# A change to a kernel

A Trainium2 kernel in Tile. Each change is traced through the code before it is run; then its result is given, and at the end why.

## The inputs

From the reference program:

~~~python
kernel_name = 'mk_gnn_preln_d1_gnn_r8_08bc4e'
_drawn_inputs = setup_inputs
def setup_inputs(seed: int=0):
    np.random.seed(seed)
    _w = jnp.asarray
    def _rec_inputs():
        import jax
        import jax.numpy as jnp
        _gk = jax.random.key(seed)
        x = -0.0003713 + 1 * jax.random.normal(jax.random.fold_in(_gk, 1), (12500, 128), jnp.float32)
        _s = jax.random.randint(jax.random.fold_in(_gk, 2), (200000,), 0, 12500, jnp.int32)
        _d = jax.random.randint(jax.random.fold_in(_gk, 3), (200000,), 0, 12500, jnp.int32)
        _loop = jnp.arange(12500, dtype=jnp.int32)
        src = jnp.concatenate([_s, _d, _loop])
        dst = jnp.concatenate([_d, _s, _loop])
        _o = jnp.argsort(dst, stable=True)
        src = src[_o]
        dst = dst[_o]
        edge_attr_48 = -4.21973e-05 + 0.999841 * jax.random.normal(jax.random.fold_in(_gk, 12), (412500, 48), jnp.float32)
        return (x, src, dst, edge_attr_48)
    x, src, dst, edge_attr_48 = _rec_inputs()
    def _L0_gnn_setup():
        import jax, jax.numpy as jnp
        import numpy as np
        N_NODES = 12500
        N_EDGES = 200000
        NODE_DIM = 128
        EDGE_DIM = 48
        GLOBAL_DIM = 64
        N_GRAPHS = 64
        HIDDEN = 256
        key = jax.random.key(seed)
        ks = jax.random.split(key, 9)
        nodes = jax.random.normal(ks[0], (N_NODES, NODE_DIM), dtype=jnp.float32)
        edges = jax.random.normal(ks[1], (N_EDGES, EDGE_DIM), dtype=jnp.float32)
        edge_index = jax.random.randint(ks[2], (2, N_EDGES), 0, N_NODES, dtype=jnp.int64)
        batch = jnp.sort(jax.random.randint(ks[3], (N_NODES,), 0, N_GRAPHS, dtype=jnp.int64))
        graph_globals = jax.random.normal(ks[4], (N_GRAPHS, GLOBAL_DIM), dtype=jnp.float32)
        in_dim = NODE_DIM + EDGE_DIM + GLOBAL_DIM
        s1 = 1.0 / np.sqrt(in_dim)
        s2 = 1.0 / np.sqrt(HIDDEN)
        W1 = jax.random.uniform(ks[5], (in_dim, HIDDEN), minval=-s1, maxval=s1, dtype=jnp.float32)
        b1 = jax.random.uniform(ks[6], (HIDDEN,), minval=-s1, maxval=s1, dtype=jnp.float32)
        W2 = jax.random.uniform(ks[7], (HIDDEN, NODE_DIM), minval=-s2, maxval=s2, dtype=jnp.float32)
        b2 = jax.random.uniform(ks[8], (NODE_DIM,), minval=-s2, maxval=s2, dtype=jnp.float32)
        return {'nodes': nodes, 'edges': edges, 'edge_index': edge_index, 'batch': batch, 'graph_globals': graph_globals, 'W1': W1, 'b1': b1, 'W2': W2, 'b2': b2}
    _L0_gnn_all = _L0_gnn_setup()
    _L0_gnn_in = {k: v for k, v in _L0_gnn_all.items() if k in ('graph_globals', 'W1', 'b1', 'W2', 'b2')}
    del _L0_gnn_all
    return {'x': x, 'src': src, 'dst': dst, 'edge_attr_48': edge_attr_48, 'L0_gnn_graph_globals': _L0_gnn_in['graph_globals'], 'L0_gnn_W1': _L0_gnn_in['W1'], 'L0_gnn_b1': _L0_gnn_in['b1'], 'L0_gnn_W2': _L0_gnn_in['W2'], 'L0_gnn_b2': _L0_gnn_in['b2']}
def setup_inputs(seed=0):
    import zlib
    import numpy as np
    out = dict(_drawn_inputs(seed))
    spreads = {}
    factors = {'L0_gnn_b1': 4.149}
    for name, (base, spread) in spreads.items():
        noise = np.random.default_rng([zlib.crc32(name.encode()), seed]).standard_normal(out[name].shape)
        drawn = base * np.exp(spread * noise) if base else spread * noise
        out[name] = jnp.asarray(drawn.astype(out[name].dtype))
    for name, factor in factors.items():
        out[name] = (out[name] * factor).astype(out[name].dtype)
    return out
~~~

## The kernel

This version passes the check below. Parts that the changes do not touch are left out, as marked.

~~~python
from contextlib import ExitStack
from itertools import groupby
import concourse.bass as bass
import concourse.tile as tile
from concourse import mybir
from concourse.bass import ds
from concourse._compat import with_exitstack
from concourse.masks import make_identity
F32 = mybir.dt.float32
I32 = mybir.dt.int32
AF = mybir.ActivationFunctionType
OP = mybir.AluOpType
AX = mybir.AxisListType
ET = mybir.EngineType
PSUM = bass.MemoryType.PSUM
P = 128
EPS = 1e-5
T = 6
CE = P * T
CG = 4
GE = CG * CE
GI = 11
IE = GI * GE
IN = 1024
BN = 512
R = 4
RZ = 2
DF = 3
GSTEP = 93
BACK = 46
WIN = 186
V = 28
ROW = 320
LEAD = 24
NV = 32
SLOTS = [(1, 6), (2, 7), (3, 8), (4, 9), (5,), (10, 11)]
NS = len(SLOTS)
HI = 64
def pieces(g):
    a = GSTEP * g - BACK if g < GI else IN - BACK
    out = []
    for bank, lo, hi in ((0, 0, BN), (1, BN, 2 * BN), (0, 2 * BN, 3 * BN)):
        s, e = max(a, lo), min(a + WIN, hi)
        if s < e:
            out.append((bank, s - lo, s - a, e - s))
    return out
class Flow:
    def __init__(self, nc, tc):
        self.nc, self.tc = nc, tc
        self.of = {"PE": nc.tensor, "ACT": nc.scalar, "DVE": nc.vector, "POOL": nc.gpsimd, "SP": nc.sync}
        self.seq = []
        self.at = None
    def op(self, eng, name, reads, writes, emit, dma=False):
        self.seq.append(dict(eng=eng, name=name, r=tuple(reads), w=tuple(writes), emit=emit, dma=dma, it=self.at))
    def chain(self, eng, name, reads, writes, *fns):
        for n, fn in enumerate(fns):
            self.op(eng, f"{name}.{n}", reads, writes, lambda i, fn=fn: [fn()])
    def order(self, loop):
        lo, hi = loop
        writer, readers, count = {}, {}, {}
        domain = lambda o: "D:" + o["name"] if o["dma"] else o["eng"]
        knows = {e: {} for e in self.of}
        self.body, self.ahead = {}, {e: {} for e in self.of}
        self.first = {}
        for n, o in enumerate(self.seq):
            o["n"] = n
            count[o["name"]] = count.get(o["name"], 0) + 1
            o["count"] = count[o["name"]]
            self.first.setdefault(o["name"], o)
        inside = lambda o: o["it"] is not None and lo <= o["it"] <= hi
        names = {o["name"] for o in self.seq if inside(o)}
        before = None
        for o in self.seq:
            e, known = o["eng"], knows[o["eng"]]
            def learn(d):
                for k, v in d["knew"].items():
                    known[k] = max(known.get(k, -1), v)
                known[domain(d)] = max(known.get(domain(d), -1), d["n"])
# ... lines 79 to 86 left out
            if inside(o):
                for name, back in self.body.get(o["name"], []):
                    for d in self.at_name(name, o["it"] - back):
                        learn(d)
            for n in sorted(deps, reverse=True):
                d = deps[n]
                if known.get(domain(d), -1) >= d["n"]:
                    continue
                if domain(d) == e == domain(o) == "PE":
                    continue
                if not inside(o):
                    o["waits"].append(d)
                elif d["name"] in names:
                    self.body.setdefault(o["name"], []).append((d["name"], o["it"] - d["it"]))
                else:
                    self.ahead[e][d["name"]] = max(self.ahead[e].get(d["name"], 0), d["count"])
                learn(d)
            if domain(o) == e:
                o["knew"] = dict(known)
            else:
                o["knew"] = dict(known)
            for k in o["w"]:
                writer[k] = o
# ... lines 110 to 113 left out
        waited = {d["name"] for o in self.seq for d in o["waits"]}
        waited |= {n for w in self.body.values() for n, _ in w} | {n for w in self.ahead.values() for n in w}
        made, self.sem, self.rank = {}, {}, {}
        for o in self.seq:
            n = o["name"]
            if n not in waited:
                continue
            key = n if n in names or o["dma"] else o["eng"]
            if key not in made:
                made[key] = [self.tc.alloc_semaphore(key.replace(".", "_")), 0]
            self.sem[n] = made[key][0]
            made[key][1] += 1
            self.rank[n, o["count"]] = made[key][1]
        self.extra = {n: 0 for n in waited}
        self.at_lo = {o["name"]: o["count"] for o in self.seq if o["it"] == lo}
        for w in self.body.values():
            for n, back in w:
                self.extra[n] = max(self.extra[n], 1 - (self.at_lo[n] - back))
    def at_name(self, name, it):
        if not hasattr(self, "index"):
            self.index = {}
        if len(self.index) == 0:
            for o in self.seq:
                self.index.setdefault((o["name"], o["it"]), []).append(o)
        return [o for o in self.index.get((name, it), []) if "knew" in o]
    def unit(self, name):
        return 16 if self.first[name]["dma"] else 1
    def prepare(self, eng):
        for n, k in sorted(self.extra.items()):
            if k and self.first[n]["eng"] == eng:
                self.of[eng].sem_inc(self.sem[n], k * self.unit(n))
    def emit(self, o, waits, i):
        eng = self.of[o["eng"]]
        for s, v in waits[1:]:
            eng.wait_ge(s, v)
        made = o["emit"](i)
        if waits:
            made[0]._wait_ge(*waits[0])
        if o["name"] in self.sem:
            made[-1].then_inc(self.sem[o["name"]], self.unit(o["name"]))
    def value(self, d):
        return (self.rank[d["name"], d["count"]] + self.extra[d["name"]]) * self.unit(d["name"])
    def straight(self, some):
        for o in some:
            self.emit(o, [(self.sem[d["name"]], self.value(d)) for d in o["waits"]], o["it"])
    def run(self):
        lo, hi = self.loop
        nc = self.nc
        start = [o for o in self.seq if o["it"] is None or o["it"] < lo]
        body = [o for o in self.seq if o["it"] == lo]
        end = [o for o in self.seq if o["it"] is not None and o["it"] > hi]
        for e in self.of:
            self.prepare(e)
        self.straight([o for o in start if o["eng"] != "PE"])
        regs = {}
        for o in body:
            for n, back in self.body.get(o["name"], []):
                u = self.unit(n)
                key = (o["eng"], u, (self.at_lo[n] - lo - back + self.extra[n]) * u)
                if key not in regs:
                    r = self.of[o["eng"]].alloc_register(f"w_{o['eng']}_{len(regs)}")
                    self.of[o["eng"]].reg_mov(r, key[2] + lo * u)
                    regs[key] = r
        def ahead(e):
            for n, c in sorted(self.ahead[e].items()):
                self.of[e].wait_ge(self.sem[n], (self.rank[n, c] + self.extra[n]) * self.unit(n))
        def repeat(o, i):
            waits = []
            for n, back in self.body.get(o["name"], []):
                u = self.unit(n)
                waits.append((self.sem[n], regs[(o["eng"], u, (self.at_lo[n] - lo - back + self.extra[n]) * u)]))
            self.emit(o, waits, i)
        def count(e):
            for (f, u, _), r in regs.items():
                if e == f:
                    self.of[e].reg_add(r, r, u)
        others = [e for e in self.of if e != "PE"]
        for e in others:
            ahead(e)
        every = {o["name"] for o in self.seq if o["it"] == hi}
        with nc.Fori(lo, hi + 1, 1, engines=[self.of[e].engine for e in others]) as i:
            for e in others:
                mine = [o for o in body if o["eng"] == e]
                for always, some in groupby(mine, lambda o: o["name"] in every):
                    with ExitStack() as last:
                        if not always:
                            last.enter_context(self.of[e].If(i < hi))
                        for o in some:
                            repeat(o, i)
            for e in others:
                count(e)
        own = [o for o in body if o["eng"] == "PE"]
        cut = [o["name"] for o in own].index(self.mark)
        with nc.Fori(0, hi - lo + 2, 1, engines=[nc.tensor.engine]) as j:
            with nc.tensor.If(j > 0):
                for o in own[cut:]:
                    repeat(o, None)
                count("PE")
            with nc.tensor.If(j < 1):
                self.straight([o for o in start if o["eng"] == "PE"])
                ahead("PE")
            with nc.tensor.If(j < hi - lo + 1):
                for o in own[:cut]:
                    repeat(o, None)
        self.straight(end)
def general(tc, x, dst, edge_attr, graph_globals, W1, b1, W2, b2, out):
    nc = tc.nc
    N, D = x.shape
    E, DE = edge_attr.shape
    G = graph_globals.shape[1]
    H = W1.shape[1]
    NCH = -(-E // CE)
    NFULL = E // CE
    TAIL = E - NFULL * CE
    TP = TAIL // T
    NB = -(-NCH // P)
    NH = H // P
    WA = 64
    with tc.tile_pool(name="any", bufs=1) as ap, tc.tile_pool(name="ps_any", bufs=1, space=PSUM) as pp:
        ident = ap.tile([P, P], F32, name="g_ident")
        make_identity(nc, ident)
        iota = ap.tile([P, WA], F32, name="g_iota")
        nc.gpsimd.iota(iota, pattern=[[1, WA]], base=0, channel_multiplier=0, allow_small_or_imprecise_dtypes=True)
        eps = ap.tile([P, 1], F32, name="g_eps")
        nc.vector.memset(eps, EPS)
        aggT = ap.tile([DE, N + WA], F32, name="g_agg")
        nc.vector.memset(aggT, 0.0)
        rel = ap.tile([P, NCH, T], F32, name="g_rel")
        lo_row = ap.tile([1, NB * P], I32, name="g_lo")
        hi_row = ap.tile([1, NB * P], I32, name="g_hi")
        for b in range(NB):
            rows = min(P, NCH - b * P)
            full = min(P, NFULL - b * P)
            di = ap.tile([P, CE], I32, name="g_di")
            nc.sync.dma_start(di[:full], dst[b * P * CE:(b * P + full) * CE].rearrange("(c e) -> c e", e=CE))
            if full < rows:
                n = CE // TAIL
                with nc.allow_non_contiguous_dma(reason="one row"):
                    nc.sync.dma_start(
                        di[full:rows, :n * TAIL].rearrange("a (n e) -> a n e", e=TAIL),
                        dst[None, None, E - TAIL:E].to_broadcast([1, n, TAIL]))
                    nc.sync.dma_start(di[full:rows, n * TAIL:], dst[None, E - TAIL:E - TAIL + CE - n * TAIL])
            df = ap.tile([P, CE], F32, name="g_df")
            nc.vector.tensor_copy(df[:rows], di[:rows])
            sp = ap.tile([P, 2], F32, name="g_sp")
# ... lines 259 to 262 left out
            for s, row in ((0, lo_row), (1, hi_row)):
                pr = pp.tile([1, P], F32, name="g_pr")
                nc.tensor.transpose(pr[:, :rows], sp[:rows, s:s + 1], ident[:rows, :rows])
                nc.vector.tensor_copy(row[:, b * P:b * P + rows], pr[:, :rows])
            dv = df.rearrange("c (p t) -> c t p", t=T)
            for t in range(T):
                pt = pp.tile([P, P], F32, name="g_pt")
                nc.tensor.transpose(pt[:, :rows], dv[:rows, t, :], ident[:rows, :rows])
                nc.scalar.copy(rel[:, b * P:b * P + rows, t], pt[:, :rows])
        def windows(ev, rv, c):
            lo, hi = [nc.values_load(row[0:1, c], min_val=0, max_val=N - 1,
                                     skip_runtime_bounds_check_because="clamped to 0..N-1 on the chip")
                      for row in (lo_row, hi_row)]
            r = ap.tile([P, T], F32, name="g_r")
            nc.vector.tensor_scalar(r, rv, float(WA), None, OP.add)
            with tc.For_i(lo, hi + 1, WA) as at:
                at = nc.s_assert_within(at, 0, N - 1, skip_runtime_bounds_check_because="at most hi")
                nc.vector.tensor_scalar(r, r, float(-WA), None, OP.add)
                oh = ap.tile([P, T, WA], F32, name="g_oh")
                nc.vector.tensor_tensor(oh, iota[:, None, :].to_broadcast([P, T, WA]),
                                        r[:, :, None].to_broadcast([P, T, WA]), OP.is_equal)
                ps = pp.tile([DE, WA], F32, name="g_ps")
                for t in range(T):
                    nc.tensor.matmul(ps, ev[:, t * DE:(t + 1) * DE], oh[:, t, :], start=(t == 0), stop=(t == T - 1))
                nc.vector.tensor_tensor(aggT[:, ds(at, WA)], aggT[:, ds(at, WA)], ps, OP.add)
        with tc.For_i(0, NFULL, 1) as c:
            e = ap.tile([P, T * DE], F32, name="g_e")
            nc.sync.dma_start(e, edge_attr[ds(c * CE, CE)].rearrange("(p t) d -> p (t d)", t=T))
            windows(e, rel[:, ds(c, 1), :].rearrange("p c t -> p (c t)"), ds(c, 1))
        if TAIL:
            e = ap.tile([P, T * DE], F32, name="g_e")
# ... lines 294 to 296 left out
        w1h = ap.tile([D, H], F32, name="g_w1h")
        w1a = ap.tile([DE, H], F32, name="g_w1a")
        w1u = ap.tile([G, H], F32, name="g_w1u")
        w2 = ap.tile([P, NH, D], F32, name="g_w2")
        b1_sb = ap.tile([P, NH], F32, name="g_b1")
        u = ap.tile([G, 1], F32, name="g_u")
        b2_sb = ap.tile([P, D], F32, name="g_b2")
        bias = ap.tile([P, NH], F32, name="g_bias")
        nc.sync.dma_start(w1h, W1[0:D])
        nc.sync.dma_start(w1a, W1[D:D + DE])
        nc.sync.dma_start(w1u, W1[D + DE:D + DE + G])
        nc.sync.dma_start(w2, W2.rearrange("(a p) d -> p a d", p=P))
        with nc.allow_non_contiguous_dma(reason="a few hundred numbers, once"):
            nc.sync.dma_start(b1_sb, b1.rearrange("(a p) -> p a", p=P))
            nc.sync.dma_start(u, graph_globals[0:1].rearrange("a g -> g a"))
        nc.sync.dma_start(b2_sb, b2[None, :].to_broadcast([P, D]))
        pb = pp.tile([P, NH], F32, name="g_pb")
        for a in range(NH):
            nc.tensor.matmul(pb[:, a:a + 1], w1u[:, a * P:(a + 1) * P], u, start=True, stop=True)
        nc.vector.tensor_tensor(bias, pb, b1_sb, OP.add)
        def rows_of(v, a, m):
            return (v[a:a + m] if isinstance(a, int) else v[ds(a, m)])
        def mlp(a, m):
            xt = ap.tile([P, D], F32, name="g_x")
            nc.sync.dma_start(xt[:m], rows_of(x, a, m))
            st = ap.tile([P, 6], F32, name="g_st")
            mv = ap.tile([P, 2], F32, name="g_mv")
            nc.vector.bn_stats(st[:m], xt[:m])
            nc.vector.bn_aggr(mv[:m], st[:m])
            sc = ap.tile([P, 1], F32, name="g_sc")
            sh = ap.tile([P, 1], F32, name="g_sh")
# ... lines 328 to 330 left out
            xn = ap.tile([P, D], F32, name="g_xn")
            nc.scalar.activation(xn[:m], xt[:m], AF.Relu, bias=sh[:m], scale=sc[:m])
            pt = pp.tile([P, P], F32, name="g_pt")
            nc.tensor.transpose(pt[:, :m], xn[:m], ident[:m, :m])
            hT = ap.tile([P, P], F32, name="g_hT")
            nc.scalar.copy(hT[:, :m], pt[:, :m])
            ag = ap.tile([DE, P], F32, name="g_ag")
            av = aggT[:, a:a + m] if isinstance(a, int) else aggT[:, ds(a, m)]
            nc.vector.tensor_scalar(ag[:, :m], av, 0.0, None, OP.add)
            hid = ap.tile([P, NH, P], F32, name="g_hid")
            for k in range(NH):
                ph = pp.tile([P, P], F32, name="g_ph")
                nc.tensor.matmul(ph[:, :m], w1h[:, k * P:(k + 1) * P], hT[:, :m], start=True, stop=False)
                nc.tensor.matmul(ph[:, :m], w1a[:, k * P:(k + 1) * P], ag[:, :m], start=False, stop=True)
                nc.scalar.activation(hid[:, k, :m], ph[:, :m], AF.Relu, bias=bias[:, k:k + 1])
            po = pp.tile([P, D], F32, name="g_po")
            for k in range(NH):
                nc.tensor.matmul(po[:m], hid[:, k, :m], w2[:, k], start=(k == 0), stop=(k == NH - 1))
            ot = ap.tile([P, D], F32, name="g_ot")
            nc.vector.tensor_tensor(ot[:m], po[:m], xt[:m], OP.add)
            nc.vector.tensor_tensor(ot[:m], ot[:m], b2_sb[:m], OP.add)
            nc.sync.dma_start(rows_of(out, a, m), ot[:m])
        whole = N // P * P
        with tc.For_i(0, whole, P) as a:
            mlp(a, P)
        if whole < N:
# ... lines 357 to 370 left out
):
    nc = tc.nc
    N, D = x.shape
    E, DE = edge_attr.shape
    G = graph_globals.shape[1]
    H = W1.shape[1]
    NH = H // P
    NIT = E // IE
    NCH = -(-E // CE)
    NFULL = E // CE
    TAIL = E - NFULL * CE
    TP = TAIL // T
    NG = -(-NCH // CG)
    NB = -(-NCH // P)
    RC = NCH - (NIT * GI + 1) * CG
    RN = N - NIT * IN
# ... lines 387 to 389 left out
    flag = ctx.enter_context(tc.tile_pool(name="flag", bufs=1))
    bad = flag.tile([1, 1], I32)
    sbufs = ExitStack()
    const = sbufs.enter_context(tc.tile_pool(name="const", bufs=1))
    psum = sbufs.enter_context(tc.tile_pool(name="psum", bufs=1, space=PSUM))
    def bank(name):
        return psum.tile([P, BN], F32, name=name)
    S = [bank("s0"), bank("s1")]
    agg = [bank("ax"), bank("ay")]
    pt = bank("pt")
    ph = [bank("ph0"), bank("ph1")]
    po = bank("po")
    lead = const.tile([P, LEAD], F32)
    wide = [const.tile([P, len(p) * CG, ROW], F32, name=f"e{s}") for s, p in enumerate(SLOTS)]
    e = [w[:, :, :T * DE] for w in wide]
    rel = const.tile([P, ((NIT + 1) * GI + 1) * q], F32)
    off = const.tile([P, (NIT + 1) * GI + 1], F32)
    worst = const.tile([P, 3], F32)
    far = const.tile([P, 1], F32)
    farm = const.tile([P, 1], F32)
    rel_i = const.tile([P, GI, q], F32)
    off_i = const.tile([P, GI], F32)
    oh = [const.tile([P, len(p) * q, V], F32, name=f"oh{s}") for s, p in enumerate(SLOTS)]
    pl = [const.tile([P, len(p), WIN], F32, name=f"pl{s}") for s, p in enumerate(SLOTS)]
    ss = [const.tile([P, len(p), DE], F32, name=f"ss{s}") for s, p in enumerate(SLOTS)]
    two = (("a", R), ("b", R), ("r", RZ))
    RR = [r for _, r in two]
    xt = [const.tile([P, r, D], F32, name=f"x{k}") for k, r in two]
    xb = [const.tile([P, r, D], F32, name=f"xb{k}") for k, r in two]
    xn = [const.tile([P, r, D], F32, name=f"xn{k}") for k, r in two]
    hT = [const.tile([P, r, P], F32, name=f"ht{k}") for k, r in two]
    ag = [const.tile([P, r, P], F32, name=f"ag{k}") for k, r in (("s", R), ("r", RZ))]
    hid = [const.tile([P, NH, r, P], F32, name=f"hid{k}") for k, r in two]
    ot = [const.tile([P, r, D], F32, name=f"ot{k}") for k, r in two]
    st = [const.tile([P, r, 6], F32, name=f"st{k}") for k, r in two]
    sm = [const.tile([P, 4, r], F32, name=f"sm{k}") for k, r in two]
    sc = [const.tile([P, r], F32, name=f"sc{k}") for k, r in two]
    sh = [const.tile([P, r], F32, name=f"sh{k}") for k, r in two]
    hold = [const.tile([P, max(NIT - 1, n) * R * D], F32, name=f"hold{k}") for k, n in (("a", -(-(NB + DF) * CE // (R * D))), ("b", 0))]
    ssr = const.tile([P, 2, DE], F32)
    w1h = const.tile([D, H], F32)
    w1a = const.tile([P, H], F32)
    w1u = const.tile([G, H], F32)
    w2 = const.tile([P, NH, D], F32)
    b1_sb = const.tile([P, NH], F32)
    u = const.tile([G, 1], F32)
    b2_sb = const.tile([P, D], F32)
    bias = const.tile([P, NH], F32)
    ident = const.tile([P, P], F32)
    iota_v = const.tile([P, V], F32)
    iota_w = const.tile([P, WIN], F32)
    eps = const.tile([P, 1], F32)
    zero = const.tile([P, 1], F32)
    base = const.tile([P, NIT + 1, GI], F32)
    nmod_i = const.tile([P, 1], I32)
    nmod = const.tile([P, 1], F32)
    m4 = const.tile([P, P // CG], F32)
    a4 = const.tile([P, CG], F32)
    aq = const.tile([P, CG, NV], F32)
    di = [hold[0][:, b * CE:(b + 1) * CE].bitcast(I32) for b in range(NB)]
    df = [hold[0][:, (NB + k) * CE:(NB + k + 1) * CE] for k in range(DF)]
    fc = [const.tile([P, 1], F32, name=f"fc{k}") for k in range(NB)]
    mf = [const.tile([P, P // CG], F32, name=f"mf{k}") for k in range(NB)]
    vv = const.tile([P, NB * P // CG], F32)
    wcol = const.tile([P, 1], F32)
    wmax = const.tile([1, 1], F32)
    f = Flow(nc, tc)
    op = f.op
    A, B, Z = 0, 1, 2
    def dma(eng, name, reads, writes, dst_ap, src_ap):
        def emit(i):
            with nc.allow_non_contiguous_dma(reason="small pieces"):
                return [f.of[eng].dma_start(dst_ap(i) if callable(dst_ap) else dst_ap, src_ap(i) if callable(src_ap) else src_ap)]
        op(eng, name, reads, writes, emit, dma=True)
    def load_dst(b):
        rows = min(P, NCH - b * P)
        full = min(P, NFULL - b * P)
        d = di[b]
        k = f"di{b}"
        dma("SP", f"ld{b}", [], [k], d[:full], dst[b * P * CE:(b * P + full) * CE].rearrange("(c e) -> c e", e=CE))
        if full < rows:
            n = CE // TAIL
            dma("SP", f"ld{b}r", [], [k + "r"], d[full:rows, :n * TAIL].rearrange("a (n e) -> a n e", e=TAIL),
                dst[None, None, E - TAIL:E].to_broadcast([1, n, TAIL]))
            dma("SP", f"ld{b}s", [], [k + "s"], d[full:rows, n * TAIL:], dst[None, E - TAIL:E - TAIL + CE - n * TAIL])
    def span(ap, i, a, n):
        return ap[ds(a(i), n)] if not isinstance(i, int) else ap[a(i):a(i) + n]
    def load_e(s, j, only=None):
        for k, g in enumerate(SLOTS[s]):
            if only not in (None, k):
                continue
            dma("SP", f"le{s}.{k}", [], [f"e{s}.{k}"], e[s][:, k * CG:(k + 1) * CG],
                lambda i, g=g: span(edge_attr, i, lambda i: (i + j) % NIT * IE + g * GE, GE).rearrange("(c p t) d -> p c (t d)", p=P, t=T))
    FULL = NFULL - (NIT * GI + 1) * CG
    def load_rest():
        at = (NIT * GI + 1) * GE
        dma("SP", "lez", [], ["e0.0", "e0.1"], e[0][:, :FULL], edge_attr[at:at + FULL * CE].rearrange("(c p t) d -> p c (t d)", p=P, t=T))
        dma("SP", "lezt", [], ["e0.1", "ezt"], e[0][:TP, FULL], edge_attr[E - TAIL:E].rearrange("(p t) d -> p (t d)", t=T))
    def rows_of(ap, i, a, m, r):
        return span(ap, i, a, m * r).rearrange("(p r) d -> p (r d)", r=r)
    def load_x(k, a, m=P, eng="ACT"):
        r = RR[k]
        dv = xt[k].rearrange("p r d -> p (r d)")
        q = m - m % 16
        dma(eng, f"lx{k}", [], [f"x{k}"], dv[:q], lambda i: rows_of(x, i, a, q, r))
        if q < m:
            dma(eng, f"lx{k}t", [], [f"x{k}t"], dv[q:m], lambda i: rows_of(x, i, lambda i: a(i) + q * r, m - q, r))
    def store(k, a, m=P, eng="SP"):
        r = RR[k]
        dv = ot[k].rearrange("p r d -> p (r d)")
        q = m - m % 16
        dma(eng, f"so{k}", [f"ot{k}"], [], lambda i: rows_of(out, i, a, q, r), dv[:q])
        if q < m:
            dma(eng, f"so{k}t", [f"ot{k}"], [], lambda i: rows_of(out, i, lambda i: a(i) + q * r, m - q, r), dv[q:m])
    flat = base.rearrange("p i g -> p (i g)")
    def dst_shape(b):
        rows = min(P, NCH - b * P)
        return rows, min(P // CG, NG - b * P // CG), b * P // CG
    def dst_1(b):
        rows, n, g0 = dst_shape(b)
        d = di[b]
        k = f"di{b}"
        src = [k] + ([k + "r", k + "s"] if b == NB - 1 else [])
        op("DVE", f"fc{b}", src, [f"fc{b}"], lambda i: [nc.vector.tensor_copy(fc[b][:rows], d[:rows, 0:1])])
        k = b % DF
        op("DVE", f"df{b}", src + [f"fc{b}"], [f"df{k}"], lambda i: [
            nc.vector.tensor_scalar(df[k][:rows], d[:rows], fc[b][:rows], (V - 1) / 2, OP.subtract, OP.subtract)])
        op("DVE", f"mf{b}", [f"fc{b}", "m4"], [f"mf{b}"], lambda i: [nc.vector.tensor_scalar(mf[b][:rows], m4[:rows], fc[b][:rows], None, OP.mult)])
    def dst_2(b):
        rows, n, g0 = dst_shape(b)
        ob, ok = (ph[1], "PH1") if b else (S[0][:, P:], "S0")
        op("PE", f"of{b}", [f"mf{b}", "aq"], [ok], lambda i: [
            nc.tensor.matmul(ob[:, g0:g0 + n], aq[:rows].rearrange("c k n -> c (k n)"), mf[b][:rows, :n], start=True, stop=True, skip_group_check=True)])
        dv = df[b % DF].rearrange("c (p t) -> c t p", t=T)
        rv = rel[:, b * P * T:(b * P + rows) * T].rearrange("p (c t) -> p t c", t=T)
        for t0 in range(0, T, 3):
            key, bk = (("PT", pt), ("PH0", ph[0]), ("PO", po))[(2 * b + t0 // 3) % 3]
            pv = bk[:, :3 * P].rearrange("p (t c) -> p t c", t=3)
            op("PE", f"td{b}.{t0}", [f"df{b % DF}", "ident"], [key],
               lambda i, t0=t0, pv=pv: [nc.tensor.transpose(pv[:, t, :rows], dv[:rows, t0 + t, :], ident[:rows, :rows]) for t in range(3)])
            op("ACT", f"cd{b}.{t0}", [key], [f"rel{b}.{t0}"], lambda i, t0=t0, pv=pv: [nc.scalar.copy(rv[:, t0:t0 + 3], pv[:, :, :rows])])
    def dst_3(bk, key, some):
        g0 = some[0] * (P // CG)
        n = min(NG, (some[-1] + 1) * (P // CG)) - g0
        vs = [f"vv{b}" for b in some]
        op("DVE", f"vv{some[0]}", [key, "base"], vs, lambda i: [
            nc.vector.tensor_tensor(vv[:, g0:g0 + n], bk[:, g0:g0 + n], flat[:, g0:g0 + n], OP.subtract)])
        op("DVE", f"of{some[0]}x", vs + ["nmod"], [f"off{b}" for b in some], lambda i: [
            nc.vector.tensor_scalar(off[:, g0:g0 + n], vv[:, g0:g0 + n], nmod, (WIN - V) / 2, OP.add, OP.add)])
    def farthest():
        op("DVE", "fa", ["rel_i"], ["far"], lambda i: [nc.vector.tensor_reduce(
            far, rel_i.rearrange("p g t -> p (g t)"), AX.X, OP.max, apply_absolute_value=True)])
        op("DVE", "fm", ["far"], ["farm"], lambda i: [nc.vector.tensor_tensor(farm, farm, far, OP.max)])
    def verdict_0():
        v0 = NG - 1
        live = NV * (NCH - v0 * CG)
        vs = [f"vv{b}" for b in range(NB)]
        op("DVE", "w0", vs, ["worst1"], lambda i: [nc.vector.tensor_reduce(worst[:, 0:1], vv[:, :v0], AX.X, OP.max, apply_absolute_value=True)])
        op("DVE", "w1", vs, ["worst2"], lambda i: [nc.vector.tensor_reduce(worst[:live, 1:2], vv[:live, v0:NG], AX.X, OP.max, apply_absolute_value=True)])
        f.chain("DVE", "w2", ["worst1", "worst2"], ["worst"],
            lambda: nc.vector.tensor_reduce(worst[:, 2:3], worst[:, 0:2], AX.X, OP.max),
            lambda: nc.vector.tensor_scalar(worst[:, 2:3], worst[:, 2:3], -(WIN - V) / 2, None, OP.add))
    def verdict_1():
        farthest()
        f.chain("DVE", "wc", ["worst", "farm"], ["wcol"],
            lambda: nc.vector.tensor_scalar(wcol, farm, -(V - 1) / 2, None, OP.add),
            lambda: nc.vector.tensor_tensor(wcol, wcol, worst[:, 2:3], OP.max))
    def verdict_2():
        op("PE", "wt", ["wcol", "ident"], ["S1"], lambda i: [nc.tensor.transpose(S[1][:1, 3 * P:], wcol, ident)])
        f.chain("DVE", "wm", ["S1"], ["wmax", "bad"],
            lambda: nc.vector.tensor_reduce(wmax, S[1][:1, 3 * P:], AX.X, OP.max),
            lambda: nc.vector.tensor_scalar(bad, wmax, 0.0, 1.0, OP.max, OP.min))
    def cols(ap, i, a, n):
        return ap[:, ds(a(i), n)] if not isinstance(i, int) else ap[:, a(i):a(i) + n]
    def fetch(j):
        it = (f.at or 0) + j
        g0, g1 = it * GI + 1, min(NG, (it + 1) * GI + 1)
        m = GI * CG
        blocks = [b for b in range(NB) if b * P < g1 * CG and (b + 1) * P > g0 * CG]
        rv = rel_i.rearrange("p g t -> p (g t)")
        op("DVE", "fr", ["relz"] + [f"rel{b}.{t0}" for b in blocks for t0 in (0, 3)], ["rel_i"], lambda i: [nc.vector.tensor_scalar(
            rv, cols(rel, i, lambda i: ((i + j) * GI + 1) * q, m * T), 0.0, None, OP.add)])
    def fetch_off(j):
        it = (f.at or 0) + j
        g0, g1 = it * GI + 1, min(NG, (it + 1) * GI + 1)
        blocks = [b for b in range(NB) if b * P < g1 * CG and (b + 1) * P > g0 * CG]
        op("DVE", "fo", ["offz"] + [f"off{b}" for b in blocks], ["off_i"], lambda i: [nc.vector.tensor_scalar(
            off_i, cols(off, i, lambda i: (i + j) * GI + 1, GI), 0.0, None, OP.add)])
    def onehot(name, o, reads, r):
        k, n = r.shape[1], r.shape[2]
        ov = o.rearrange("p (k n) v -> p k n v", k=k)
        op("DVE", f"oh{name}", reads + ["iota_v"], [f"oh{name}"], lambda i: [nc.vector.tensor_tensor(
            ov, iota_v[:, None, None, :].to_broadcast([P, k, n, V]), r[:, :, :, None].to_broadcast([P, k, n, V]), OP.is_equal)])
    def windows(name, out, reads, o):
        op("DVE", f"pl{name}", reads + ["iota_w"], [f"pl{name}"], lambda i: [
            nc.vector.tensor_scalar(out[:, j], iota_w, o[j], None, OP.is_equal) for j in range(len(o))])
    def onehots(s):
        g = SLOTS[s]
        onehot(s, oh[s], ["rel_i"], rel_i[:, g[0] - 1:g[0]] if len(g) == 1 else rel_i[:, g[0] - 1:g[1]:g[1] - g[0]])
    def places(s):
        windows(s, pl[s], ["off_i"], [off_i[:, v - 1:v] for v in SLOTS[s]])
    def add_up(name, k, o, ev, sv, reads, n):
        m = -(-n // CG)
        op("PE", f"su{name}", [f"oh{name}"] + reads, [f"S{k}"], lambda i: [
            nc.tensor.matmul(
                S[k][NV * c:NV * c + V, j * DE:(j + 1) * DE], o[:, (j * CG + c) * T + t], ev[:, j * CG + c, t * DE:(t + 1) * DE],
                start=(t == 0), stop=(t == T - 1), skip_group_check=True)
            for j in range(m) for t in range(T) for c in range(min(CG, n - j * CG))])
        op("ACT", f"ss{name}", [f"S{k}"], [f"ss{name}"], lambda i: [nc.scalar.copy(sv.rearrange("p j d -> p (j d)"), S[k][:, :m * DE])])
    def sums(s):
        m = len(SLOTS[s])
        add_up(s, s % 2, oh[s], e[s], ss[s], [f"e{s}.{j}" for j in range(m)], m * CG)
    def place(s, fresh=(), part=None):
# ... lines 603 to 605 left out
        seen = set()
        def emit(i):
            seen.clear()
            out = []
            for _, j, bk, at, frm, w in todo:
                h = HI * bk
                out.append(nc.tensor.matmul(agg[bk][h:h + DE, at:at + w], sv[:, j], pv[:, j, frm:frm + w],
                                            start=bk in fresh and bk not in seen, stop=True, skip_group_check=True))
                seen.add(bk)
            return out
        op("PE", f"pc{s}" + ("" if part is None else f".{part}"), [f"ss{s}", f"pl{s}"], [f"bk{b}" for b in sorted({v[2] for v in todo})], emit)
    def stats(k, m=P):
        op("DVE", f"st{k}", [f"x{k}", f"x{k}t"], [f"st{k}"], lambda i: [nc.vector.bn_stats(st[k][:m, r], xt[k][:m, r]) for r in range(RR[k])])
    def variance(k, m=P):
        s = sm[k][:m]
        op("DVE", f"sm{k}.0", [f"st{k}"], [f"sm{k}a"], lambda i: [
            nc.vector.tensor_tensor(s[:, 0:2], st[k][:m, :, 1:3].rearrange("p r c -> p c r"), st[k][:m, :, 4:6].rearrange("p r c -> p c r"), OP.add)])
        op("DVE", f"sm{k}.1", [f"st{k}"], [f"sm{k}b"], lambda i: [
            nc.vector.tensor_tensor(s[:, 2], st[k][:m, :, 1], st[k][:m, :, 4], OP.subtract)])
        f.chain("DVE", f"sm{k}.2", [f"sm{k}a"], [f"sm{k}b"],
            lambda: nc.vector.tensor_tensor(s[:, 2], s[:, 2], s[:, 2], OP.mult),
            lambda: nc.vector.scalar_tensor_tensor(s[:, 3], s[:, 2], D / 4.0, s[:, 1], OP.mult, OP.add))
        op("ACT", f"sq{k}", [f"sm{k}b", "eps"], [f"sc{k}"], lambda i: [nc.scalar.activation(sc[k][:m], s[:, 3], AF.Sqrt, bias=eps[:m], scale=1.0 / D)])
    def shift(k, m=P):
        s = sm[k][:m]
        f.chain("DVE", f"sh{k}", [f"sm{k}a"], [f"sc{k}", f"sh{k}"],
            lambda: nc.vector.reciprocal(sc[k][:m], sc[k][:m]),
            lambda: nc.vector.scalar_tensor_tensor(sh[k][:m], s[:, 0], -0.5, sc[k][:m], OP.mult, OP.mult))
    def norm(k, m=P):
        op("ACT", f"xn{k}", [f"x{k}", f"x{k}t", f"sc{k}", f"sh{k}"], [f"xn{k}"], lambda i: [
            nc.scalar.activation(xn[k][:m, r], xt[k][:m, r], AF.Relu, bias=sh[k][:m, r:r + 1], scale=sc[k][:m, r:r + 1]) for r in range(RR[k])])
    def add_b(k, m=P):
        op("POOL", f"xb{k}", [f"x{k}", f"x{k}t", "b2"], [f"xb{k}"], lambda i: [
            nc.gpsimd.tensor_tensor(xb[k][:m], xt[k][:m], b2_sb[:m, None, :].to_broadcast([m, RR[k], D]), OP.add)])
    def turn(k, m=P, bk=None, key="PT", eng="ACT"):
        pv = (pt if bk is None else bk)[:, :RR[k] * P].rearrange("p (r c) -> p r c", r=RR[k])
        copy = nc.scalar.copy if eng == "ACT" else nc.vector.tensor_copy
        op("PE", f"tu{k}", [f"xn{k}", "ident"], [key], lambda i: [nc.tensor.transpose(pv[:, r, :m], xn[k][:m, r], ident[:m, :m]) for r in range(RR[k])])
        op(eng, f"hT{k}", [key], [f"hT{k}"], lambda i: [copy(hT[k][:, :, :m], pv[:, :, :m])])
    def sums_out(k, m=P):
        h, r = HI * (k % 2), RR[k]
        op("ACT", f"ag{k}", [f"bk{k % 2}"], [f"ag{k}"], lambda i: [
            nc.scalar.copy(ag[k // 2][h:h + DE, :, :m], agg[k % 2][h:h + DE, :m * r].rearrange("p (c r) -> p r c", r=r))])
    def layer_x(name, key, o, k, a, first=True, m=P):
        op("PE", f"hh{name}", [f"hT{k}", "w1h"], [key], lambda i: [
            nc.tensor.matmul(o, w1h[:, a * P:(a + 1) * P], hT[k][:, :, :m], start=first, stop=False, skip_group_check=True)])
    def layer_e(name, key, o, k, a, m=P):
        h = HI * (k % 2)
        op("PE", f"ha{name}", [f"ag{k}", "w1a", "w1b"], [key], lambda i: [
            nc.tensor.matmul(o, w1a[h:h + DE, a * P:(a + 1) * P], ag[k // 2][h:h + DE, :, :m], start=False, stop=True, skip_group_check=True)])
    def relu(name, key, o, k, a, m=P, eng="ACT"):
        if eng == "ACT":
            op("ACT", f"hi{name}", [key, "bias"], [f"hid{k}.{a}"], lambda i: [
                nc.scalar.activation(hid[k][:, a, :, :m], o, AF.Relu, bias=bias[:, a:a + 1])])
        else:
            op("DVE", f"hi{name}", [key, "bias"], [f"hid{k}.{a}"], lambda i: [
                nc.vector.tensor_scalar(hid[k][:, a, :, :m], o, bias[:, a:a + 1], 0.0, OP.add, OP.max)])
    middle = [(a, k) + v for a, bs in enumerate(((("PH0", ph[0]), ("PH1", ph[1])), (("PT", pt), ("PO", po)))) for k, v in enumerate(bs)]
    def layers(fn):
        for a, k, key, bk in middle:
            fn(f"{k}.{a}", key, bk.rearrange("p (r c) -> p r c", r=R), k, a)
    def second(k, m=P, bk=None, key="PO", keep=None):
        ov = (po if bk is None else bk)[:, :RR[k] * D].rearrange("p (r d) -> p r d", r=RR[k])
        op("PE", f"w2{k}", [f"hid{k}.{a}" for a in range(NH)] + ["w2"], [key], lambda i: [
            nc.tensor.matmul(ov[:m, r], hid[k][:, a, r, :m], w2[:, a], start=(a == 0), stop=(a == NH - 1)) for r in range(RR[k]) for a in range(NH)])
        if keep is None:
            op("DVE", f"ot{k}", [key, f"xb{k}"], [f"ot{k}"], lambda i: [nc.vector.tensor_tensor(ot[k][:m], ov[:m], xb[k][:m], OP.add)])
        else:
            op("DVE", f"ho{k}", [key, f"xb{k}"] + (["spare"] if k == A else []), [f"hold{k}.{keep(f.at)}"], lambda i: [nc.vector.tensor_tensor(
                cols(hold[k], i, lambda i: keep(i) * (R * D), R * D).rearrange("p (r d) -> p r d", r=R), ov, xb[k], OP.add)])
    def store_held():
        for j in range(NIT - 1):
            for k in (A, B):
                dma("SP", "soh", [f"hold{k}.{j}"], [], rows_of(out, j, lambda j: j * IN + k * BN, P, R), hold[k][:, j * R * D:(j + 1) * R * D])
    def prologue():
# ... lines 681 to 686 left out
                load_x(A, lambda i: 0, eng="SP")
                load_x(B, lambda i: BN, eng="SP")
            for k in (0, 1):
                if (s, k) != (5, 1) and k < len(SLOTS[s]):
                    load_e(s, 1, k)
        load_x(Z, lambda i: NIT * IN, RN // RZ, eng="SP")
        pool = lambda name, w, fn, r=(): op("POOL", name, r, w, lambda i: [fn()])
        pool("id0", ["ident"], lambda: nc.gpsimd.memset(ident, 0.0))
        pool("id1", ["ident"], lambda: nc.gpsimd.affine_select(
            out=ident, in_=ident, compare_op=OP.not_equal, fill=1.0, base=0, pattern=[[-1, P]], channel_multiplier=1), ["ident"])
        pool("s5z", ["ss5"], lambda: nc.gpsimd.memset(ss[5][:, 0], 0.0))
        pool("io0", ["nmod_i"], lambda: nc.gpsimd.iota(nmod_i, pattern=[[0, 1]], base=0, channel_multiplier=1))
        pool("io1", ["iota_v"], lambda: nc.gpsimd.iota(iota_v, pattern=[[2, V]], base=1 - V, channel_multiplier=0, allow_small_or_imprecise_dtypes=True))
        pool("io2", ["base"], lambda: nc.gpsimd.iota(base, pattern=[[IN, NIT + 1], [GSTEP, GI]], base=(WIN - V) // 2 - BACK, channel_multiplier=0,
                                                     allow_small_or_imprecise_dtypes=True))
        pool("io3", ["iota_w"], lambda: nc.gpsimd.iota(iota_w, pattern=[[1, WIN]], base=0, channel_multiplier=0, allow_small_or_imprecise_dtypes=True))
        pool("offz", ["offz"], lambda: nc.gpsimd.memset(off[:, NG:], 0.0))
        dma("POOL", "lw1u", [], ["w1u"], w1u, W1[D + DE:D + DE + G])
        dma("POOL", "lu", [], ["u"], u, graph_globals[0:1].rearrange("a g -> g a"))
        dma("POOL", "lb1", [], ["b1"], b1_sb, b1.rearrange("(a p) -> p a", p=P))
        dma("POOL", "lw1h", [], ["w1h"], w1h, W1[0:D])
        dma("POOL", "lw1a", [], ["w1a"], w1a[0:DE], W1[D:D + DE])
        dma("POOL", "lw1b", [], ["w1b"], w1a[HI:HI + DE], W1[D:D + DE])
        dma("POOL", "lw2", [], ["w2"], w2, W2.rearrange("(a p) d -> p a d", p=P))
        dma("POOL", "lb2", [], ["b2"], b2_sb, b2[None, :].to_broadcast([P, D]))
        pool("relz", ["relz"], lambda: nc.gpsimd.memset(rel[:, NCH * T:], 0.0))
        op("DVE", "c0", [], ["eps", "zero", "worst1", "worst2"], lambda i: [
            nc.vector.memset(zero, 0.0), nc.vector.memset(eps, EPS), nc.vector.memset(worst, 0.0)])
        op("DVE", "sz", [], ["S0", "S1"], lambda i: [nc.vector.memset(S[k][:, :2 * DE], 0.0) for k in range(2)])
        blank = lambda name, key, dst_ap, shape: op("ACT", name, ["zero"], [key], lambda i: [
            nc.scalar.copy(dst_ap, zero[:shape[0]].to_broadcast(shape) if len(shape) == 2 else zero[:shape[0], :, None].to_broadcast(shape))])
        op("ACT", "c1", ["eps"], ["sc0"], lambda i: [nc.scalar.activation(sc[0][:, 0:1], eps, AF.Sqrt, bias=eps)])
        for k in (A, B):
            for a in range(NH):
                blank(f"hidz{k}.{a}", f"hid{k}.{a}", hid[k][:, a], [P, R, P])
            blank(f"xbz{k}", f"xb{k}", xb[k], [P, R, D])
        f.chain("DVE", "nm", [], ["nmod_i", "nmod"],
            lambda: nc.vector.tensor_scalar(nmod_i, nmod_i, NV - 1, None, OP.bitwise_and),
            lambda: nc.vector.tensor_copy(nmod, nmod_i))
        op("DVE", "m4", ["ident"], ["m4"], lambda i: [nc.vector.tensor_reduce(m4, ident.rearrange("c (g k) -> c g k", k=CG), AX.X, OP.add)])
        f.chain("DVE", "aq", ["ident"], ["a4", "aq"],
            lambda: nc.vector.tensor_reduce(a4, ident.rearrange("c (g k) -> c k g", k=CG), AX.X, OP.add),
            lambda: nc.vector.tensor_copy(aq, a4[:, :, None].to_broadcast([P, CG, NV])))
        op("DVE", "c3", ["iota_v"], ["iota_v"], lambda i: [nc.vector.tensor_scalar(iota_v, iota_v, 0.5, None, OP.mult)])
        for b in range(NB):
            dst_1(b)
            dst_2(b)
        dst_3(S[0][:, P:], "S0", [0])
        onehot(5, oh[5][:, q:], ["rel0.0", "rel0.3"], rel[:, :q].rearrange("p (g t) -> p g t", g=1))
        op("PE", "su5", ["oh5", "e5.1"], ["S1"], lambda i: [
            nc.tensor.matmul(S[1][NV * c:NV * c + V, DE:2 * DE], oh[5][:, (CG + c) * T + t], e[5][:, CG + c, t * DE:(t + 1) * DE],
                             start=(t == 0), stop=(t == T - 1), skip_group_check=True)
            for t in range(T) for c in range(CG)])
        load_e(5, 1, 1)
        op("ACT", "ss5", ["S1"], ["ss5"], lambda i: [nc.scalar.copy(ss[5][:, 1], S[1][:, DE:2 * DE])])
        fetch(1)
        onehots(0)
        onehots(1)
        windows(5, pl[5], ["off0"], [off[:, 0:1], off[:, 0:1]])
        op("PE", "bi", ["w1u", "u"], ["PH1"], lambda i: [
            nc.tensor.matmul(ph[1][:, NG + a:NG + a + 1], w1u[:, a * P:(a + 1) * P], u, start=True, stop=True, skip_group_check=True) for a in range(NH)])
        onehots(2)
        op("DVE", "bj", ["PH1", "b1"], ["bias"], lambda i: [nc.vector.tensor_tensor(bias, ph[1][:, NG:NG + NH], b1_sb, OP.add)])
        dst_3(ph[1], "PH1", range(1, NB))
        fetch_off(1)
        places(0)
        places(1)
        op("DVE", "spare", [], ["spare"] + [f"di{b}" for b in range(NB)] + [f"di{NB - 1}r", f"di{NB - 1}s"] + [f"df{k}" for k in range(DF)],
           lambda i: [nc.vector.memset(hold[0][:, 0:1], 0.0)])
        for s in (3, 4, 5):
            onehots(s)
        for s in (2, 3, 4):
            places(s)
        op("DVE", "f0", ["rel0.0", "rel0.3"], ["farm"], lambda i: [nc.vector.tensor_reduce(farm, rel[:, :q], AX.X, OP.max, apply_absolute_value=True)])
    def body(it):
        f.at = it
        def add_slots(*some):
            for s in some:
                sums(s)
                if it < NIT - 1:
                    load_e(s, 1)
# ... lines 768 to 789 left out
        for k in (A, B):
            second(k, P, ph[k], f"PH{k}", keep)
        for k in (A, B):
            add_b(k)
# ... lines 794 to 811 left out
    def epilogue():
# ... lines 813 to 821 left out
        rest = lambda j, c: P if j * CG + c < FULL else TP
        op("PE", "sur", ["oh0", "oh1", "e0.0", "e0.1", "ezt"], ["S0"], lambda i: [
            nc.tensor.matmul(S[0][NV * c:NV * c + V, j * DE:(j + 1) * DE], oh[j][:rest(j, c), c * T + t], e[0][:rest(j, c), j * CG + c, t * DE:(t + 1) * DE],
                             start=(t == 0), stop=(t == T - 1), skip_group_check=True)
            for j in range(2) for t in range(T) for c in range(min(CG, RC - j * CG))])
        op("ACT", "ssr", ["S0"], ["ssr"], lambda i: [nc.scalar.copy(ssr.rearrange("p j d -> p (j d)"), S[0][:, :2 * DE])])
        place(5, (0,), 0)
        turn(Z, m, S[1], "S1")
        verdict_0()
        verdict_1()
        todo = [(j,) + v for j, g in enumerate((1, 2)) for v in pieces(g)]
        op("PE", "pcr", ["ssr", "pl0", "pl1"], ["bk0"], lambda i: [
            nc.tensor.matmul(agg[bk][:DE, at:at + w], ssr[:, j], pl[j][:, 0, frm:frm + w], start=False, stop=True, skip_group_check=True)
            for j, bk, at, frm, w in todo])
        sums_out(Z, m)
        zr = [S[0][:, a * RN:(a + 1) * RN].rearrange("p (r c) -> p r c", r=RZ) for a in range(NH)]
        for a in range(NH):
            layer_x(f"z{a}", "S0", zr[a], Z, a, a == 0, m)
        for a in range(NH):
            layer_e(f"z{a}", "S0", zr[a], Z, a, m)
        for a in range(NH):
            relu(f"z{a}", "S0", zr[a], Z, a, m)
        second(A, P, ph[A], "PH0")
        store(A, lambda i: (i - 1) * IN)
        verdict_2()
        second(B, P, ph[B], "PH1")
        store(B, lambda i: (i - 1) * IN + BN, eng="ACT")
        second(Z, m, pt, "PT")
        store(Z, lambda i: i * IN, m)
        for e_ in f.of:
            op(e_, f"rb{e_}", ["bad"], [], lambda i, e_=e_: [f.of[e_].reg_load(flag_of[f.of[e_].engine], bad[0:1, 0:1])])
    flags = nc.alloc_registers("bad")
    flag_of = {r.engine: r for r in flags}
    prologue()
    for it in range(NIT):
        body(it)
    epilogue()
    f.at = NIT + 1
    ends = [f"ot{k}" for k in range(3)] + [f"x{k}" for k in (A, B)] + [f"hold{k}.{j}" for k in (A, B) for j in range(NIT - 1)]
    op("SP", "end", [], ends, lambda i: [nc.sync.nop(nofuse=True)])
    f.order((0, NIT - 1))
    f.mark = "su3"
    tc.mark_branch_hint_location("skip", engines=[ET.PE, ET.DVE])
    with tc.tile_critical(no_gpsimd_drain=True):
        f.run()
    isbad = nc.snap(flags, min_val=0, max_val=1)
    sbufs.close()
    with tc.If(isbad >= 1, label="skip"):
        general(tc, x, dst, edge_attr, graph_globals, W1, b1, W2, b2, out)
_INS = ["x", "dst", "edge_attr_48", "L0_gnn_graph_globals", "L0_gnn_W1", "L0_gnn_b1", "L0_gnn_W2", "L0_gnn_b2"]
_OUTS = [((12500, 128), "float32")]
def kernel(**inputs):
    import numpy as _np
    import concourse.bacc as _bacc
    import concourse.tile as _tile
    from concourse import mybir as _mybir
    from concourse.bass_utils import run_bass_kernel_spmd as _run
    nc = _bacc.Bacc("TRN2", target_bir_lowering=False, num_devices=1)
    arrays, args = {}, []
    for name in _INS:
        a = _np.ascontiguousarray(inputs[name])
        arrays[f"in_{name}_dram"] = a
        args.append(nc.dram_tensor(f"in_{name}_dram", a.shape, _mybir.dt.from_np(a.dtype), kind="ExternalInput").ap())
    for i, (shape, dtype) in enumerate(_OUTS):
        dt = _mybir.dt.from_np(_np.dtype(dtype))
        args.append(nc.dram_tensor(f"out_{i}_dram", shape, dt, kind="ExternalOutput").ap())
    with _tile.TileContext(nc) as tc:
        kernel_body(tc, *args)
    r = _run(nc, [arrays], core_ids=[0])
    got = tuple(r.results[0][f"out_{i}_dram"] for i in range(len(_OUTS)))
    return got[0]
~~~

## The check

Each version is built for the chip and then run in the instruction-level simulator with its race detector on. The run must end, and the outputs must be finite and agree with the reference within bounds. A version can fail by a data race, a semaphore race, a deadlock, NaN or inf, wrong values, a read of memory that it has not written, or a refusal by the build. The simulator fills memory that was never written with NaN and refuses most reads of bytes that still belong to an earlier tile. Tile gives a tile its slot at its first write; tiles of one tag take their slots in the order in which the code first writes them, while other ready work may be reordered; a deadlock over slots is found when the kernel is built.

## Change 1, to the kernel above

~~~diff
--- before.py
+++ after.py
@@ -202,19 +202,23 @@
                             repeat(o, i)
             for e in others:
                 count(e)
+        self.straight([o for o in start if o["eng"] == "PE"])
+        ahead("PE")
         own = [o for o in body if o["eng"] == "PE"]
-        cut = [o["name"] for o in own].index(self.mark)
-        with nc.Fori(0, hi - lo + 2, 1, engines=[nc.tensor.engine]) as j:
-            with nc.tensor.If(j > 0):
-                for o in own[cut:]:
-                    repeat(o, None)
-                count("PE")
-            with nc.tensor.If(j < 1):
-                self.straight([o for o in start if o["eng"] == "PE"])
-                ahead("PE")
-            with nc.tensor.If(j < hi - lo + 1):
-                for o in own[:cut]:
-                    repeat(o, None)
+        with nc.Fori(lo, hi + 1, 1, engines=[nc.tensor.engine]) as j:
+            for brief, some in groupby(own, lambda o: o["name"] in self.brief):
+                some = list(some)
+                if not brief:
+                    for o in some:
+                        repeat(o, None)
+                    continue
+                with nc.tensor.If(j > lo):
+                    for o in some:
+                        repeat(o, None)
+                with nc.tensor.If(j < lo + 1):
+                    for o in some:
+                        repeat(dict(o, emit=self.brief[o["name"]]), None)
+            count("PE")
         self.straight(end)
 def general(tc, x, dst, edge_attr, graph_globals, W1, b1, W2, b2, out):
     nc = tc.nc
@@ -717,8 +721,7 @@
             nc.scalar.copy(dst_ap, zero[:shape[0]].to_broadcast(shape) if len(shape) == 2 else zero[:shape[0], :, None].to_broadcast(shape))])
         op("ACT", "c1", ["eps"], ["sc0"], lambda i: [nc.scalar.activation(sc[0][:, 0:1], eps, AF.Sqrt, bias=eps)])
         for k in (A, B):
-            for a in range(NH):
-                blank(f"hidz{k}.{a}", f"hid{k}.{a}", hid[k][:, a], [P, R, P])
+            blank(f"hidz{k}", f"hid{k}.0", hid[k][:, 0, 0], [P, P])
             blank(f"xbz{k}", f"xb{k}", xb[k], [P, R, D])
         f.chain("DVE", "nm", [], ["nmod_i", "nmod"],
             lambda: nc.vector.tensor_scalar(nmod_i, nmod_i, NV - 1, None, OP.bitwise_and),
@@ -728,6 +731,7 @@
             lambda: nc.vector.tensor_reduce(a4, ident.rearrange("c (g k) -> c k g", k=CG), AX.X, OP.add),
             lambda: nc.vector.tensor_copy(aq, a4[:, :, None].to_broadcast([P, CG, NV])))
         op("DVE", "c3", ["iota_v"], ["iota_v"], lambda i: [nc.vector.tensor_scalar(iota_v, iota_v, 0.5, None, OP.mult)])
+        op("DVE", "phz", [], ["PH0", "PH1"], lambda i: [nc.vector.memset(ph[k], 0.0) for k in (A, B)])
         for b in range(NB):
             dst_1(b)
             dst_2(b)
@@ -860,7 +864,7 @@
     ends = [f"ot{k}" for k in range(3)] + [f"x{k}" for k in (A, B)] + [f"hold{k}.{j}" for k in (A, B) for j in range(NIT - 1)]
     op("SP", "end", [], ends, lambda i: [nc.sync.nop(nofuse=True)])
     f.order((0, NIT - 1))
-    f.mark = "su3"
+    f.brief = {f"w2{k}": lambda i, k=k: [nc.tensor.matmul(ph[k][:, 0:1], hid[k][:, 0, 0], w2[:, 0, 0:1], start=True, stop=True)] for k in (A, B)}
     tc.mark_branch_hint_location("skip", engines=[ET.PE, ET.DVE])
     with tc.tile_critical(no_gpsimd_drain=True):
         f.run()
~~~

### Trace

1. The diff, hunk by hunk.
 - `run`: the rotated PE loop (`hi - lo + 2` trips, cut at `su3`) becomes a straight prologue, `ahead("PE")`, and a loop `lo..hi`. Names in `self.brief` get two `If` branches.
 - Prologue blanks: `hidz{k}.{a}` over all of `hid[k][:, a]` becomes `hidz{k}` over `hid[k][:, 0, 0]`, key `hid{k}.0`.
 - New DVE op `phz`: memset of `ph[0]` and `ph[1]`, keys PH0 and PH1.
 - `f.mark` becomes `f.brief`, with keys `w20` and `w21`: one matmul into `ph[k][:, 0:1]`.

2. Sizes. `IE` = 11·4·768 = 33792, so `NIT` = 412500 // 33792 = 12, giving lo = 0 and hi = 11. `NCH` = 538, `NB` = 5, `NG` = 135. `R*D` = 512, one whole bank.

3. Does PE still issue the same order? Old: j=0 gave start, ahead, own[:cut]. j=1 gave own[cut:], count, own[:cut]. j=12 gave own[cut:] and count. New: start, ahead, then for j=0..11 the whole of own and count. Flattened, both are start, ahead, and 12 times (own[:cut], own[cut:], count), so the registers advance at the same point. `count("PE")` sits outside both `If` blocks and runs once per trip.

4. Are the branches exclusive and complete? On j=0, `j > lo` is false and `j < lo + 1` is true, so the brief runs. On j=1, j=6 and j=11 the full form runs. `second(A)` and `second(B)` are consecutive in the body, and their only other ops are DVE `ho{k}`, so in `own` the two names are neighbours and `groupby` yields one group. `some = list(some)` keeps it usable twice.

5. Do the names match? `second` uses `f"w2{k}"` with k = 0, 1, giving `w20` and `w21`. The DVE chain `w2` is named `w2.0` and `w2.1`, and `own` holds only PE ops. The epilogue's `w20` goes through `straight`, which uses the stored full emit.

6. Semaphores of the brief. `repeat(dict(o, emit=...))` keeps the name and engine. `emit` puts the wait on `made[0]` and the increment on `made[-1]`, here the same matmul. On trip 0 the sem of `w20` gains 1, as it does from the full form later. With a wait on an earlier trip, for a name with `at_lo` 1 and back 1, `at_lo` - back is 0, `extra` is 1, and `prepare` adds that 1 before the loop. Only one branch runs, so there is no double increment, and both increments come from the same queue. No wait loses its setter.

7. Is the brief legal? lhsT `hid[k][:, 0, 0]` is [128,128], rhs `w2[:, 0, 0:1]` is [128,1], out `ph[k][:, 0:1]` is [128,1]: fp32, SBUF operands, PSUM output, one bank. The `bi` matmuls are also one column wide. `start=True, stop=True` opens and closes its own group. `w2` in the lambda is the SBUF tile, and k is bound by default.

8. Who wrote what the brief reads? `hid[k][:, 0, 0]` comes from `hidz{k}`, under key `hid{k}.0`, which `w2{k}` lists as a read. Its name is outside `names`, so it goes into `self.ahead["PE"]` unless already known, and `ahead("PE")` waits before the loop. The blank's shape has length 2, so `zero[:128].to_broadcast([P, P])`, a [128,1] column spread over 128, is taken. `w2` is covered by `lw2` in the same manner.

9. Is the rest of `hid` read before it is written? On trip 0 only the brief reads `hid` in `w2{k}`. On trip 1 the full form reads all of `hid[k]`. `middle` covers (a=0,1) by (k=0,1), and `relu` with m=P writes all of `hid[k][:, a, :, :m]`. The calls in the body are left out, but `w2{k}` lists `hid{k}.a` for both a, so it waits for those writers. The kernel needs real `hid` for iteration 0 by trip 1, as 11 held slots hold iterations 0..10 and the epilogue stores iteration 11. This closes on the key list, with the place of `layers` in the body unseen.

10. What does `ho{k}` read on trip 0? `ov` is the whole of `ph[k][:, :512]`, and the brief writes only column 0. Would columns 1..511 be NaN? `phz` sets both full banks to 0.0 first. After it, PH0 takes transposes of `df` in [:, :384], for example td0.3 with (0+1)%3 = 1. PH1 takes `of1..of4` in columns below 135 and `bi` in 135:137. All are finite: `df` is loaded indices minus the first index `fc` and a constant, `mf` is the mask `m4` times `fc`, and `bias` inputs are real weights. Column 0 becomes 0·w2 = 0. Should trip 0 have `layers` before `second`, the contents would be layer outputs, also finite.

11. Does `start=True` spoil the other columns? The Trainium skill on PSUM says `first_mm` clears bits over the bank but not data, and bytes not written stay readable by VectorE. So memset and prologue values survive for `ho`. Later full forms start with `start=(a == 0)`, which overwrites per r, so stale data is not added.

12. Can the junk in `hold` reach the output? `keep` lies in the left-out lines. Before the change trip 0 already wrote a meaningless zero there, since `hid` and `xb` were blank. `store_held` stores slots 0..10, which must come from trips 1..11. Any slot trip 0 fills that is stored therefore has to be rewritten by a later trip for the right result; the address is unchanged, and zero becomes other finite junk. `hold{k}.{keep}` writes are all on DVE in program order.

13. Is `phz` ordered against PE? It is recorded before `dst_1(0)` with writes PH0 and PH1. td0.3 writes PH0 and of1 writes PH1, so the write keys put a dependency on it, crossing from DVE to PE and not skipped by the PE-only exemption. It has no reads and is the first op recorded with the keys PH0 and PH1, so DVE cannot stall on it. A [128,512] fp32 VectorE write to PSUM is legal. DVE's next op is `fc0`, on other memory.

14. Is `ho`'s read of old columns ordered? It waits for `w2{k}`, on the PE queue behind the transposes and `bi`. The skill says matmuls complete in program order on TensorE, so those writes have landed. The bank's earlier readers (`cd`, `vv1`, `bj`) precede `w2{k}` through the PH keys, so the brief collides with none of them.

15. Removed blanks. `hid{k}.1` has no writer before the loop. Its first writer in the loop merely loses a write-after-write dependency on `hidz{k}.1`, as `order` rebuilds dependencies and waits from `seq`. No fixed count names the old blanks. `self.mark` had its only printed use in the removed lines.

16. Weighing. No fault was found in order, counts, operands or coverage. The riskiest access is `ho{k}` on trip 0, reading 511 columns the brief does not write; `nc.vector.memset(ph[k], 0.0)` closes it for finiteness. Remaining doubt lies in the unseen `keep` and body order. The version is expected to pass.

Verdict before the run: it passes the check (chance of passing: 88 in 100).

### Result

The version passed the check. It also gave the right result on a Trainium2 chip.

## Why change 1 passed

A near version read memory that it had not written, or went out of bounds:

~~~text
RuntimeError: Attempt to read data for psum tensor ph0_70 (id: 6) accessed memory that's partially uninitialized
~~~

From that version to this one:

~~~diff
--- before.py
+++ after.py
@@ -722,6 +722,5 @@
         op("ACT", "c1", ["eps"], ["sc0"], lambda i: [nc.scalar.activation(sc[0][:, 0:1], eps, AF.Sqrt, bias=eps)])
         for k in (A, B):
-            for a in range(NH):
-                blank(f"hidz{k}.{a}", f"hid{k}.{a}", hid[k][:, a], [P, R, P])
+            blank(f"hidz{k}", f"hid{k}.0", hid[k][:, 0, 0], [P, P])
             blank(f"xbz{k}", f"xb{k}", xb[k], [P, R, D])
         f.chain("DVE", "nm", [], ["nmod_i", "nmod"],
@@ -733,4 +732,5 @@
             lambda: nc.vector.tensor_copy(aq, a4[:, :, None].to_broadcast([P, CG, NV])))
         op("DVE", "c3", ["iota_v"], ["iota_v"], lambda i: [nc.vector.tensor_scalar(iota_v, iota_v, 0.5, None, OP.mult)])
+        op("DVE", "phz", [], ["PH0", "PH1"], lambda i: [nc.vector.memset(ph[k], 0.0) for k in (A, B)])
         for b in range(NB):
             dst_1(b)
~~~

The weakest place is the first loop trip. There the short form of `w20`/`w21` writes only `ph[k][:, 0:1]`, yet DVE's `ho{k}` still reads `ov`, which spans `ph[k][:, :RR[k] * D]`: 4·128 = 512 columns, the whole bank. The other 511 columns must already hold something finite.

The line that supplies it is `nc.vector.memset(ph[k], 0.0)` in `phz`, recorded before `dst_1(0)` and keyed PH0 and PH1, so later users of both banks are ordered behind it. Without it the printed prologue writers cover only part: the `td` transposes fill at most `[:, :3 * P]` = 384 columns of `ph[0]`; `of1` to `of4` and `bi` reach column 136 of `ph[1]`.

The near version lacks `phz`, and its message names `ph0_70` as "partially uninitialized". That fits columns of `ph[0]` from 384 up; the reader is likely `ho0` on trip 0, as the message names no instruction.

The deciding rules: the checker refuses reads of unwritten PSUM (message), and a skill page says `first_mm` clears bits, not data, so the zeros outlast the short matmul's `start=True`. The near version's full `hid` blanks cannot help, since its short matmul would read just `hid[k][:, 0, 0]`, which this version still blanks.

The trace in hindsight. The forecast was right. Steps 10 and 11 decided it: 511 columns unwritten by the short matmul, filled by `phz`, kept because `first_mm` clears only bits. Step 3's flattening also holds: 13 old trips and 12 new ones give the same PE order.

Step 10's "transposes of `df` in [:, :384]" recounts correctly; beyond that only `phz` writes before the loop in the printed code. Step 10's worry was finiteness; the checker's message concerns unwritten PSUM, closed by the same line.

Steps 9, 10 and 12 rested partly on left-out lines: the place of `layers`, and `keep`. The pass settles those doubts for the values: trip 0's contents in `hold` do not reach the output.

To carry over. When a first-trip instruction is cut to write fewer columns of a PSUM bank, check the unchanged reader's full extent and find an ordered earlier write for every column the short form skips.
